# Q, K and V weights fetched into a resident SBUF buffer during the first FFN block, with the attention prologue reordered around it

A Trainium2 kernel in raw Bass, reviewed for correctness before it was run.

## The reference

~~~python
import numpy as np
import jax
import jax.numpy as jnp
def _softmax(x, axis=-1):
    return jax.nn.softmax(x, axis=axis)
def _gelu(x):
    return jax.nn.gelu(x, approximate=True)
def _silu(x):
    return jax.nn.silu(x)
def _sigmoid(x):
    return jax.nn.sigmoid(x)
def _layernorm(x, axis=-1, eps=1e-05):
    m = jnp.mean(x, axis=axis, keepdims=True)
    v = jnp.var(x, axis=axis, keepdims=True)
    return (x - m) / jnp.sqrt(v + eps)
def _scatter_add(tgt, idx, src, axis=0):
    return tgt.at[idx].add(src)
def _segment_sum(src, seg, n):
    return jax.ops.segment_sum(src, seg, n)
kernel_name = 'mk_macaron_d1_jaxref_r8_f1ea65'
def setup_inputs(seed: int=0):
    np.random.seed(seed)
    _w = jnp.asarray
    def _L0_attn_setup():
        import jax, jax.numpy as jnp
        import numpy as np
        B, S, D_MODEL = (4, 256, 128)
        NUM_HEADS, HEAD_DIM = (16, 64)
        EPS = 1e-06
        key = jax.random.key(seed)
        ks = jax.random.split(key, 6)
        hd = NUM_HEADS * HEAD_DIM
        scale_in = 1.0 / np.sqrt(D_MODEL)
        scale_hd = 1.0 / np.sqrt(hd)
        return {'x': jax.random.normal(ks[0], (B, S, D_MODEL), dtype=jnp.float32), 'w_q': jax.random.normal(ks[1], (D_MODEL, hd), dtype=jnp.float32) * scale_in, 'w_k': jax.random.normal(ks[2], (D_MODEL, hd), dtype=jnp.float32) * scale_in, 'w_v': jax.random.normal(ks[3], (D_MODEL, hd), dtype=jnp.float32) * scale_in, 'w_proj': jax.random.normal(ks[4], (hd, D_MODEL), dtype=jnp.float32) * scale_hd, 'b_proj': jax.random.normal(ks[5], (D_MODEL,), dtype=jnp.float32) * 0.01, 'ln_gamma': jnp.ones((D_MODEL,), dtype=jnp.float32), 'ln_beta': jnp.zeros((D_MODEL,), dtype=jnp.float32)}
    _L0_attn_in = _L0_attn_setup()
    def _L0_ffn_setup():
        import jax, jax.numpy as jnp
        import numpy as np
        BLOCK = 16
        _GRID = jnp.array([0.0, 0.5, 1.0, 1.5, 2.0, 3.0, 4.0, 6.0], dtype=jnp.float32)
        _MID = jnp.array([0.25, 0.75, 1.25, 1.75, 2.5, 3.5, 5.0], dtype=jnp.float32)
        def fp4_quant_dequant(x):
            shape = x.shape
            xb = x.reshape(shape[:-1] + (shape[-1] // BLOCK, BLOCK))
            scale = jnp.max(jnp.abs(xb), axis=-1, keepdims=True) / 6.0
            scale = jnp.maximum(scale, jnp.float32(1e-12))
            xn = xb / scale
            idx = jnp.searchsorted(_MID, jnp.abs(xn))
            q = _GRID[idx] * jnp.sign(xn) * scale
            return q.reshape(shape)
        def fp4_linear(x, w):
            xq = fp4_quant_dequant(x)
            wq = fp4_quant_dequant(w)
            return jnp.einsum('bsk,nk->bsn', xq, wq)
        key = jax.random.key(seed)
        k1, k2, k3, k4 = jax.random.split(key, 4)
        H, I = (128, 352)
        x = jax.random.normal(k1, (4, 512, H), dtype=jnp.float32)
        w_gate = jax.random.normal(k2, (I, H), dtype=jnp.float32) * 0.02
        w_up = jax.random.normal(k3, (I, H), dtype=jnp.float32) * 0.02
        w_down = jax.random.normal(k4, (H, I), dtype=jnp.float32) * 0.02
        return {'x': x, 'w_gate': w_gate, 'w_up': w_up, 'w_down': w_down}
    _L0_ffn_in = _L0_ffn_setup()
    _d = {'L0_attn_x': _L0_attn_in['x'], 'L0_attn_w_q': _L0_attn_in['w_q'], 'L0_attn_w_k': _L0_attn_in['w_k'], 'L0_attn_w_v': _L0_attn_in['w_v'], 'L0_attn_w_proj': _L0_attn_in['w_proj'], 'L0_attn_b_proj': _L0_attn_in['b_proj'], 'L0_attn_ln_gamma': _L0_attn_in['ln_gamma'], 'L0_attn_ln_beta': _L0_attn_in['ln_beta'], 'L0_ffn_w_gate': _L0_ffn_in['w_gate'], 'L0_ffn_w_up': _L0_ffn_in['w_up'], 'L0_ffn_w_down': _L0_ffn_in['w_down']}
    _x0 = _d['L0_attn_x']
    _d['L0_attn_x'] = jax.random.normal(jax.random.fold_in(jax.random.key(seed), 1), (16, 512, 128), dtype=_x0.dtype)
    del _x0
    return _d
def reference(L0_attn_x, L0_attn_w_q, L0_attn_w_k, L0_attn_w_v, L0_attn_w_proj, L0_attn_b_proj, L0_attn_ln_gamma, L0_attn_ln_beta, L0_ffn_w_gate, L0_ffn_w_up, L0_ffn_w_down):
    def _L0_attn_ref(x, w_q, w_k, w_v, w_proj, b_proj, ln_gamma, ln_beta):
        import jax, jax.numpy as jnp
        import numpy as np
        B, S, D_MODEL = (4, 256, 128)
        NUM_HEADS, HEAD_DIM = (16, 64)
        EPS = 1e-06
        def split_heads(t):
            b, s, _ = t.shape
            return t.reshape(b, s, NUM_HEADS, HEAD_DIM).transpose(0, 2, 1, 3)
        q = split_heads(x @ w_q)
        k = split_heads(x @ w_k)
        v = split_heads(x @ w_v)
        scale = HEAD_DIM ** (-0.5)
        attn = jnp.einsum('bnqd,bnkd->bnqk', q, k) * scale
        attn = jax.nn.softmax(attn, axis=-1)
        o = jnp.einsum('bnqk,bnkd->bnqd', attn, v)
        o = o.transpose(0, 2, 1, 3).reshape(x.shape[0], x.shape[1], NUM_HEADS * HEAD_DIM)
        y = o @ w_proj + b_proj + x
        mean = jnp.mean(y, axis=-1, keepdims=True)
        var = jnp.var(y, axis=-1, keepdims=True)
        y = (y - mean) * jax.lax.rsqrt(var + EPS) * ln_gamma + ln_beta
        return y
    def _L0_ffn_ref(x, w_gate, w_up, w_down):
        import jax, jax.numpy as jnp
        import numpy as np
        BLOCK = 16
        _GRID = jnp.array([0.0, 0.5, 1.0, 1.5, 2.0, 3.0, 4.0, 6.0], dtype=jnp.float32)
        _MID = jnp.array([0.25, 0.75, 1.25, 1.75, 2.5, 3.5, 5.0], dtype=jnp.float32)
        def fp4_quant_dequant(x):
            shape = x.shape
            xb = x.reshape(shape[:-1] + (shape[-1] // BLOCK, BLOCK))
            scale = jnp.max(jnp.abs(xb), axis=-1, keepdims=True) / 6.0
            scale = jnp.maximum(scale, jnp.float32(1e-12))
            xn = xb / scale
            idx = jnp.searchsorted(_MID, jnp.abs(xn))
            q = _GRID[idx] * jnp.sign(xn) * scale
            return q.reshape(shape)
        def fp4_linear(x, w):
            xq = fp4_quant_dequant(x)
            wq = fp4_quant_dequant(w)
            return jnp.einsum('bsk,nk->bsn', xq, wq)
        gate = fp4_linear(x, w_gate)
        y = fp4_linear(x, w_up)
        h = jax.nn.silu(gate) * y
        return fp4_linear(h, w_down)
    x = L0_attn_x
    x = x + 0.5 * _L0_ffn_ref(_layernorm(x, axis=-1), L0_ffn_w_gate, L0_ffn_w_up, L0_ffn_w_down)
    x = x + _L0_attn_ref(_layernorm(x, axis=-1), L0_attn_w_q, L0_attn_w_k, L0_attn_w_v, L0_attn_w_proj, L0_attn_b_proj, L0_attn_ln_gamma, L0_attn_ln_beta)
    x = x + 0.5 * _L0_ffn_ref(_layernorm(x, axis=-1), L0_ffn_w_gate, L0_ffn_w_up, L0_ffn_w_down)
    return x
_drawn_inputs = setup_inputs
def setup_inputs(seed=0):
    import zlib
    import numpy as np
    out = dict(_drawn_inputs(seed))
    spreads = {'L0_attn_ln_gamma': (1.0, 0.2), 'L0_attn_ln_beta': (0.0, 0.1)}
    factors = {'L0_attn_b_proj': 8.0,
     'L0_ffn_w_gate': 7.721,
     'L0_ffn_w_up': 7.578,
     'L0_ffn_w_down': 7.614}
    for name, (base, spread) in spreads.items():
        noise = np.random.default_rng([zlib.crc32(name.encode()), seed]).standard_normal(out[name].shape)
        drawn = base * np.exp(spread * noise) if base else spread * noise
        out[name] = jnp.asarray(drawn.astype(out[name].dtype))
    for name, factor in factors.items():
        out[name] = (out[name] * factor).astype(out[name].dtype)
    return out
~~~

## The kernel before

This version passed the check below.

Parts that the change does not touch are left out, as marked.

~~~python
from contextlib import ExitStack
import concourse.bass as bass
from concourse import mybir
F32 = mybir.dt.float32
F32R = mybir.dt.float32r
I32 = mybir.dt.int32
ALU = mybir.AluOpType
ACT = mybir.ActivationFunctionType
AX = mybir.AxisListType
B, S, D = 16, 512, 128
NH, HD = 16, 64
PAIRS = NH // 2
NP = B * PAIRS
FF = 352
T = S // 128
BLK = 16
XB = D // BLK
HB = FF // BLK
FP = 384
FT = FP // 128
EXP_BITS = 0x40800000
ALPHA = 0.75 * 2.0 ** 22
BETA = 1.5 * 2.0 ** 22
SIXTH = 1.0 / 6.0
SIXTH_TIE = (1.0 + 2.0 ** -22) / 6.0
class Mem:
    def __init__(self, nc, ctx):
        self.nc, self.ctx = nc, ctx
    def sb(self, name, shape, dt=F32):
        return self.ctx.enter_context(self.nc.sbuf_tensor(name, shape, dt))
    def ps(self, name, shape):
        return self.ctx.enter_context(self.nc.psum_tensor(name, shape, F32))
    def sem(self, name):
        return self.ctx.enter_context(self.nc.semaphore(name))
# ... lines 35 to 38 left out
class Norms:
# ... lines 40 to 56 left out
    def moments(self, nc, dve, c, groups, i, slots, eps):
# ... lines 58 to 60 left out
        v.tensor_tensor(mv[:, 0, :], stats[:, :, 1], stats[:, :, 4], ALU.add)
        v.tensor_tensor(mv[:, 1, :], stats[:, :, 1], stats[:, :, 4], ALU.subtract)
        v.tensor_tensor(mv[:, 2, :], stats[:, :, 2], stats[:, :, 5], ALU.add).then_inc(self.mom, 1)
        dve.wait_ge(self.mom, 3 * c + 1)
# ... lines 65 to 88 left out
class Quant:
# ... lines 90 to 118 left out
    def exponents(self, nc, dve, c, i, n):
        dve.wait_ge(self.scaled, c + 1)
        nc.vector.tensor_scalar(self.magic[i][:, 0:n * BLK].bitcast(I32), self.val[i][:, 0:n * BLK].bitcast(I32),
                                EXP_BITS, None, ALU.bitwise_and).then_inc(self.exps, 1)
    def magics(self, nc, act, c, i, n):
        act.wait_ge(self.exps, c + 1)
        nc.scalar.activation(self.magic[i][:, 0:n * BLK], self.magic[i][:, 0:n * BLK], ACT.Copy,
                             scale=ALPHA, bias=BETA).then_inc(self.s_magic, 1)
    def add(self, nc, dve, c, i, n):
        dve.wait_ge(self.s_magic, c + 1)
        nc.vector.tensor_tensor(self.val[i][:, 0:n * BLK], self.val[i][:, 0:n * BLK], self.magic[i][:, 0:n * BLK],
                                ALU.add).then_inc(self.added, 1)
    def subtract(self, nc, dve, c, i, n):
        dve.wait_ge(self.added, c + 1)
        nc.vector.tensor_tensor(self.val[i][:, 0:n * BLK], self.val[i][:, 0:n * BLK], self.magic[i][:, 0:n * BLK],
                                ALU.subtract).then_inc(self.grid, 1)
    def rescale(self, nc, pool, c, dst, i, n):
        pool.wait_ge(self.grid, c + 1)
        val, scale = self.val[i][:, 0:n * BLK], self.scale[i][:, 0:n]
        if len(dst.shape) == 3:
            val, scale = blocks(val), per_block(scale, n)
        else:
            t = dst.shape[1]
            val = val.rearrange("p (t b i) -> p t b i", t=t, i=BLK)
            scale = scale.rearrange("p (t b i) -> p t b i", t=t, i=1).broadcast_to([128, t, n // t, BLK])
        nc.gpsimd.tensor_tensor(dst, val, scale, ALU.mult).then_inc(self.quant, 1)
def make_program(nc, x_in, w_q, w_k, w_v, w_proj, b_proj, gamma_in, beta_in, w_gate, w_up, w_down, out):
    v, a, g, pe_ = nc.vector, nc.scalar, nc.gpsimd, nc.tensor
    x_g = x_in.rearrange("b (t p) d -> b p t d", p=128)
    out_g = out.rearrange("b (t p) d -> b p t d", p=128)
    with ExitStack() as whole:
        mem = Mem(nc, whole)
        ident = mem.sb("ident", [128, 128])
        neg_half = mem.sb("neg_half", [128, 2 * T])
        gamma = mem.sb("gamma", [128, D])
        beta = mem.sb("beta", [128, D])
        bproj = mem.sb("bproj", [128, D])
        wguT = mem.sb("wguT", [128, 2, FP])
        wdT = mem.sb("wdT", [128, FT, D])
        x1 = nc.dram_tensor("x1", (B, 128, T * D), F32, kind="Internal").ap()
        Y = mem.sb("Y", [128, B, T * D])
        xhT = mem.sb("xhT", [128, B * S])
        s_ident = mem.sem("s_ident")
        s_const = mem.sem("s_const")
        s_wraw = mem.sem("s_wraw")
        def there(n, count):
            return not isinstance(n, int) or 0 <= n < count
        def wait(eng, sem, count):
            if not isinstance(count, int) or count > 0:
                eng.wait_ge(sem, count)
        def ffn_block(last):
            tag = "L" if last else "F"
            LAG_N, LAG_A, LAG_H, LAG_B, LAG_C = (0, 1, 2, 3, 4) if last else (4, 0, 1, 2, 3)
            LOOP = range(3, B // 2)
            with ExitStack() as scope:
                m = Mem(nc, scope)
                two = range(2)
                xin = [m.sb(f"{tag}xin{i}", [128, T * D]) for i in two]
                x1in = [m.sb(f"{tag}x1in{i}", [128, T * D]) for i in two]
                xn = [m.sb(f"{tag}xn{i}", [128, T * D]) for i in two]
                xm = [m.sb(f"{tag}xm{i}", [128, T * D]) for i in two]
                xq = [m.sb(f"{tag}xq{i}", [128, T * D]) for i in two]
                xqT = [m.sb(f"{tag}xqT{i}", [128, S]) for i in two]
                sg = [m.sb(f"{tag}sg{i}", [128, FF]) for i in two]
                h = [m.sb(f"{tag}h{i}", [128, T * FF]) for i in two]
                q = [m.sb(f"{tag}q{i}", [128, T, FP]) for i in two]
# ... lines 185 to 193 left out
                EPS = (1e-5, 1e-6 if last else 1e-5)
# ... lines 195 to 217 left out
                NW = FT * FP
# ... lines 219 to 232 left out
                    for j in range(LOOP.stop, LOOP.stop + 2):
                        body(j)
                def slots(tA, tN):
                    return [0] * tA + [1] * tN
                def stage(j, par, lag):
                    return 2 * j + par - lag, (par - lag) % 2
                with nc.Block() as block:
                    @block.sync
                    def _(sp):
                        if not last:
                            wraw = h[1][:, 0:NW].rearrange("p (k f) -> p k f", k=3)
                            sp.wait_ge(s_pad, 1)
                            for k, w in enumerate((w_gate, w_up)):
                                sp.dma_start(wraw[:, k, 0:256].rearrange("p (t d) -> p t d", t=2),
                                             w[0:256, :].rearrange("(t p) d -> p t d", p=128)).then_inc(s_wraw, 16)
                                sp.dma_start(wraw[0:FF - 256, k, 256:384], w[256:FF, :]).then_inc(s_wraw, 16)
                            sp.dma_start(wraw[:, 2, 0:FF], w_down).then_inc(s_wraw, 16)
                            for i in two:
                                sp.dma_start(tiles(xin[i][:, :]), x_g[i]).then_inc(s_x[i], 16)
                            for dst, src in ((gamma, gamma_in), (beta, beta_in), (bproj, b_proj)):
                                sp.dma_start(dst[:, :], src.rearrange("(a d) -> a d", a=1).broadcast_to([128, D])).then_inc(s_const, 16)
                            for c in range(B):
                                sp.dma_start(tiles(Y[:, c, :]), x_g[c]).then_inc(s_xy, 16)
                            sp.wait_ge(s_const, 48)
                            sp.wait_ge(s_xy, 16 * B)
                        else:
                            for i in two:
                                sp.dma_start(x1in[i][:, :], x1[i]).then_inc(s_x[i], 16)
                        def step(j, par):
                            c, i = stage(j, par, 0)
                            if there(c + 2, B) and there(c, B):
                                if last:
                                    sp.wait_ge(s_x2, c + 1)
                                    sp.dma_start(x1in[i][:, :], x1[bass.ds(c + 2, 1)].rearrange("o p n -> (o p) n")).then_inc(s_x[i], 16)
                                else:
                                    sp.wait_ge(norms.out[0], c + 1)
                                    sp.dma_start(tiles(xin[i][:, :]),
                                                 x_g[bass.ds(c + 2, 1)].rearrange("o p t d -> (o p) t d")).then_inc(s_x[i], 16)
                            c, i = stage(j, par, LAG_C)
                            if there(c, B):
                                sp.wait_ge(s_res, c + 1)
                                if last:
                                    sp.dma_start(out_g[bass.ds(c, 1)].rearrange("o p t d -> (o p) t d"),
                                                 tiles(xout[i][:, :])).then_inc(s_out[i], 16)
                                else:
                                    sp.dma_start(x1[bass.ds(c, 1)].rearrange("o p n -> (o p) n"),
                                                 xout[i][:, :]).then_inc(s_out[i], 16)
# ... lines 280 to 291 left out
                    def _(dve):
                        if not last:
# ... lines 294 to 298 left out
                            qh.add(nc, dve, 0, 1, NW // BLK)
                            qh.subtract(nc, dve, 0, 1, NW // BLK)
                        else:
                            dve.wait_ge(s_const, 48)
                        def step(j, par):
# ... lines 304 to 348 left out
                            if tB:
                                qh.subtract(nc, dve, cB + W0, iB, k)
                            hidden(2)
                            if tN and last:
# ... lines 353 to 358 left out
                            if tA:
                                qx.add(nc, dve, cA, iA, T * XB)
                                qx.subtract(nc, dve, cA, iA, T * XB)
                            if tN and last:
                                dve.wait_ge(s_bet, cN + 1)
# ... lines 364 to 367 left out
                    def _(pool):
                        if not last:
                            g.memset(h[1][:, :], 0.0).then_inc(s_pad, 1)
                            g.memset(ident[:, :], 0.0).then_inc(s_ident, 1)
                            g.memset(neg_half[:, :], -0.5).then_inc(s_ident, 1)
                            pool.wait_ge(s_ident, 2)
                            g.affine_select(out=ident[:, :], in_=ident[:, :], compare_op=ALU.not_equal, fill=1.0,
                                            base=0, pattern=[[-1, 128]], channel_multiplier=1).then_inc(s_ident, 1)
                            qh.divide(nc, pool, 0, blocks(h[1][:, 0:NW]), 1, NW // BLK)
# ... lines 377 to 403 left out
                    @block.scalar
                    def _(act):
                        if not last:
                            qh.magics(nc, act, 0, 1, NW // BLK)
                            for k in range(3):
                                act.wait_ge(s_wT_ps, k + 1)
                                src = (pT, pD, pH[0])[k]
                                dst = wguT[:, k, :] if k < 2 else wdT[:, :, :].rearrange("p t d -> p (t d)")
                                a.activation(dst, src[:, 0:FP], ACT.Copy, scale=1.0 if k < 2 else 0.5).then_inc(s_wT, 1)
                        def step(j, par):
                            (cN, iN), (cA, iA), (cH, iH), (cB, iB), (cC, iC) = (
                                stage(j, par, lag) for lag in (LAG_N, LAG_A, LAG_H, LAG_B, LAG_C))
                            tN, tA, tH, tB, tC = (there(c, B) for c in (cN, cA, cH, cB, cC))
                            def silu(t):
                                if tH:
                                    act.wait_ge(s_gu, 4 * cH + t + 1)
                                    wait(act, s_h, 4 * cH + t - 1)
                                    a.activation(sg[t % 2][:, :], pGU[:, t % 2, 0, 0:FF], ACT.Silu).then_inc(s_silu, 1)
                            def transposed(tt):
                                if tC:
                                    for t in tt:
                                        act.wait_ge(s_hqT_ps, 4 * cC + t + 1)
                                        a.activation(hqT[iC][:, :, t * 128:(t + 1) * 128],
                                                     pH[t % 2][:, 0:FP].rearrange("p (c k) -> p c k", c=FT),
                                                     ACT.Copy).then_inc(s_hqT, 1)
                            transposed(range(T))
                            if tH:
                                act.wait_ge(s_xqT_ps, cH + 1)
                                a.activation(xqT[iH][:, :], pT[:, :], ACT.Copy).then_inc(s_xqT, 1)
                            silu(0)
                            if tB:
                                qh.magics(nc, act, cB + W0, iB, T * HB)
                            if tA:
                                act.wait_ge(norms.sh, 2 * j + par + 1)
                                norms.apply(nc, 0, par, xn[iA][:, :], xin[iA][:, :])
                                if last:
                                    a.activation(y_of(cA), xin[iA][:, :], ACT.Copy).then_inc(s_x2y, 1)
                            silu(1)
                            if tN:
                                if not last:
                                    wait(act, s_y, cN - 1)
                                if not tA:
                                    act.wait_ge(norms.sh, 2 * j + par + 1)
                                norms.apply(nc, 1, par, xm[iN][:, :], y_of(cN) if last else xout[iN][:, :])
                            silu(2)
                            if tC:
                                act.wait_ge(s_down, cC + 1)
                                wait(act, s_out[iC], 16 * (j + (par - LAG_C - iC) // 2))
                                a.activation(xout[iC][:, :], pD[:, :], ACT.Copy).then_inc(s_res, 1)
                            silu(3)
                            if tA:
                                qx.magics(nc, act, cA, iA, T * XB)
                            if tN and not last:
                                act.wait_ge(s_nT_ps, cN + 1)
                                a.activation(xhT[:, bass.ds(cN * S, S)], pT[:, :], ACT.Copy).then_inc(s_nT, 1)
                        steps(act, step)
                    @block.tensor
                    def _(pe):
                        def tr(dst, src):
                            return pe_.transpose(dst, src, ident[:, :])
                        if not last:
                            pe.wait_ge(s_ident, 3)
# ... lines 466 to 473 left out
                        def step(j, par):
# ... lines 475 to 500 left out
                            gate_up((0, 1))
                            if tC:
                                if last:
                                    pe.wait_ge(s_x2y, cC + 1)
                                elif isinstance(cC, int) and cC == 0:
                                    pe.wait_ge(s_xy, 16 * B)
                                wait(pe, s_res, cC)
                                pe_.matmul(pD[:, :], ident[:, :], y_of(cC), start=True, stop=False)
                                for t in range(T):
                                    pe.wait_ge(s_hqT, 4 * cC + t + 1)
                                    for c in range(FT):
                                        ins = pe_.matmul(pD[:, t * 128:(t + 1) * 128], hqT[iC][:, c, t * 128:(t + 1) * 128],
                                                         wdT[:, c, :], start=False, stop=t == T - 1 and c == FT - 1)
                                ins.then_inc(s_down, 1)
                            gate_up((2, 3))
                            if tN and not last:
                                pe.wait_ge(norms.out[1], cN + 1)
                                pe.wait_ge(s_xqT, min(cH + 1, B) if isinstance(cH, int) else cH + 1)
                                for t in range(T):
                                    ins = tr(pT[:, t * 128:(t + 1) * 128], xm[iN][:, t * 128:(t + 1) * 128])
                                ins.then_inc(s_nT_ps, 1)
                        steps(pe, step)
        ffn_block(False)
        attention(nc, w_q, w_k, w_v, w_proj, ident, xhT, Y)
        ffn_block(True)
def attention(nc, w_q, w_k, w_v, w_proj, ident, xhT, Y):
    v, a, g, pe_ = nc.vector, nc.scalar, nc.gpsimd, nc.tensor
    NX = 2 * NP
    KT = S // 128
    UNITS = KT * NX
    LOOP = range(2, NP // 2)
    SCALE = float(HD) ** -0.5
    VC = HD + 1
    PC = D + 1
    def there(n, count):
        return not isinstance(n, int) or 0 <= n < count
    def wait(eng, sem, count):
        if not isinstance(count, int) or count > 0:
            eng.wait_ge(sem, count)
    def steps(eng, body):
        for j in range(LOOP.start):
            body(j)
        with eng.Fori(LOOP.start, LOOP.stop) as j:
            body(j)
        body(LOOP.stop)
    def half(hd):
        return slice(64 * hd, 64 * hd + 64)
    with ExitStack() as scope:
        m = Mem(nc, scope)
        W = m.sb("W", [128, PAIRS, 3, 2, 128], F32R)
        wst = [m.sb(f"wst{i}", [128, 3, 2, 128], F32R) for i in range(2)]
        wpa = m.sb("wpa", [VC, NH, PC])
        ones = m.sb("ones", [128, 1])
        xf = [m.sb(f"xf{i}", [128, S]) for i in range(2)]
        xc = [m.sb(f"xc{i}", [128, 2, S], F32R) for i in range(2)]
        QA = [m.sb(f"QA{i}", [128, 2, S], F32R) for i in range(2)]
        QB = [m.sb(f"QB{i}", [128, 2, S], F32R) for i in range(2)]
        KA = [m.sb(f"KA{i}", [128, 2, S], F32R) for i in range(2)]
        KB = [m.sb(f"KB{i}", [128, 2, S], F32R) for i in range(2)]
        VA = [m.sb(f"VA{i}", [128, KT, 2, VC], F32R) for i in range(2)]
        VB = [m.sb(f"VB{i}", [128, KT, 2, VC], F32R) for i in range(2)]
        E = [m.sb(f"E{i}", [128, S]) for i in range(4)]
        EH = [m.sb(f"EH{i}", [128, S], F32R) for i in range(4)]
        EL = [m.sb(f"EL{i}", [128, S], F32R) for i in range(4)]
        OT = [m.sb(f"OT{i}", [VC, S]) for i in range(2)]
        nmax = [m.sb(f"nmax{i}", [128, KT]) for i in range(2)]
        rcp = m.sb("rcp", [128, 4, 2])
        pS = [m.ps(f"pS{i}", [128, S]) for i in range(2)]
        pX = [m.ps(f"pX{i}", [128, S]) for i in range(2)]
        pO = m.ps("pO", [128, S])
        pM = m.ps("pM", [128, S])
        pY = m.ps("pY", [128, 2, 256])
        pR = m.ps("pR", [128, 128])
        s_raw = m.sem("s_raw")
        s_wp = m.sem("s_wp")
        s_whi = m.sem("s_whi")
        s_wsplit = m.sem("s_wsplit")
        s_one = m.sem("s_one")
        s_wpa = m.sem("s_wpa")
        s_zero = m.sem("s_zero")
        s_ones = m.sem("s_ones")
        s_wst = [m.sem(f"s_wst{i}") for i in range(2)]
        s_xf = [m.sem(f"s_xf{i}") for i in range(2)]
        s_xhi = m.sem("s_xhi")
        s_xc = m.sem("s_xc")
        s_q = m.sem("s_q")
        s_k = m.sem("s_k")
        s_v = m.sem("s_v")
        s_qhi = m.sem("s_qhi")
        s_khi = m.sem("s_khi")
        s_vhi = m.sem("s_vhi")
        s_qlo = m.sem("s_qlo")
        s_klo = m.sem("s_klo")
        s_vlo = m.sem("s_vlo")
        s_xs = m.sem("s_xs")
        s_max = m.sem("s_max")
        s_mrow = m.sem("s_mrow")
        s_mcopy = m.sem("s_mcopy")
        s_scores = m.sem("s_scores")
        s_exp = m.sem("s_exp")
        s_eh = m.sem("s_eh")
        s_el = m.sem("s_el")
        s_pv = m.sem("s_pv")
        s_ot = m.sem("s_ot")
        s_proj = m.sem("s_proj")
        s_rcp = m.sem("s_rcp")
        s_y = m.sem("s_yadd")
        raw = E + xf
        with nc.Block() as block:
            @block.sync
            def _(sp):
                for k, w in enumerate((w_q, w_k, w_v)):
                    for c in range(2):
                        sp.dma_start(raw[2 * k + c][:, :], w[:, c * 512:c * 512 + 512]).then_inc(s_raw, 16)
                sp.wait_ge(s_wpa, 1)
                sp.dma_start(wpa[0:HD, :, 0:D], w_proj.rearrange("(h p) d -> p h d", p=HD)).then_inc(s_wp, 16)
                sp.wait_ge(s_wsplit, 6)
                for i in range(2):
                    sp.dma_start(wst[i][:, :, :, :].bitcast(F32), W[:, i, :, :, :].bitcast(F32)).then_inc(s_wst[i], 16)
                    sp.dma_start(xf[i][:, :], xhT[:, 0:S]).then_inc(s_xf[i], 16)
                sp.wait_ge(s_wp, 16)
                with sp.Fori(0, NP // 2 - 1) as j:
                    for par in range(2):
                        i = 2 * j + par
                        sp.wait_ge(s_v, i + 1)
                        sp.dma_start(wst[par][:, :, :, :].bitcast(F32),
                                     W[:, bass.ds((i + 2) % PAIRS, 1), :, :, :]
                                     .rearrange("p o k h n -> p (o k) h n").bitcast(F32)).then_inc(s_wst[par], 16)
                        sp.wait_ge(s_xc, i + 1)
                        sp.dma_start(xf[par][:, :], xhT[:, bass.ds(((j + 1) // 4) * S, S)]).then_inc(s_xf[par], 16)
            @block.gpsimd
            def _(pool):
                g.memset(ones[:, :], 1.0).then_inc(s_one, 1)
                pool.wait_ge(s_one, 1)
                def split_hi(i, k, par):
                    pool.wait_ge(s_xf[par], 16 * k)
                    wait(pool, s_v, i - 1)
                    g.tensor_tensor(xc[par][:, 0, :], xf[par][:, :], ones[:, :].broadcast_to([128, S]),
                                    ALU.mult).then_inc(s_xhi, 1)
                def split_lo(i, par):
                    pool.wait_ge(s_xhi, i + 1)
                    g.tensor_tensor(xc[par][:, 1, :], xf[par][:, :], xc[par][:, 0, :].bitcast(F32),
                                    ALU.subtract).then_inc(s_xc, 1)
                split_hi(0, 1, 0)
                split_lo(0, 0)
                def body(j):
                    for par in range(2):
                        i = 2 * j + par
                        for s in range(8):
                            n = 8 * (i - 1) + s
                            if there(n - 1, UNITS):
                                u = (s - 1) % 4
                                pool.wait_ge(s_eh, n)
                                g.tensor_tensor(EL[u][:, :], E[u][:, :], EH[u][:, :].bitcast(F32),
                                                ALU.subtract).then_inc(s_el, 1)
                            if s == 1 and there(i + 1, NP):
                                split_hi(i + 1, j + 1 + par, 1 - par)
                            if s == 5 and there(i + 1, NP):
                                split_lo(i + 1, 1 - par)
                for j in range(LOOP.start):
                    body(j)
                with pool.Fori(LOOP.start, LOOP.stop - 1) as j:
                    body(j)
                body(LOOP.stop - 1)
                body(LOOP.stop)
            @block.scalar
            def _(act):
                for k in range(3):
                    for c in range(2):
                        act.wait_ge(s_raw, 96)
                        a.activation(W[:, 4 * c:4 * c + 4, k, 0, :], raw[2 * k + c][:, :].rearrange("p (j n) -> p j n", n=128),
                                     ACT.Copy).then_inc(s_whi, 1)
                def body(j):
                    for par in range(2):
                        i = 2 * j + par
                        for s in range(8):
                            n = 8 * (i - 1) + s
                            x = 2 * (i - 1) + s // 4
                            if s == 1 and there(i, NP):
                                act.wait_ge(s_q, i + 1)
                                for hd in range(2):
                                    a.activation(QA[par][half(hd), hd, :], pM[half(hd), :], ACT.Copy,
                                                 scale=SCALE).then_inc(s_qhi, 1)
                            if s == 2 and there(i, NP):
                                for hd in range(2):
                                    act.wait_ge(s_qhi, 4 * i + 1 + hd)
                                    a.activation(QB[par][half(hd), hd, :], QA[par][half(hd), hd, :].bitcast(F32),
                                                 ACT.Copy).then_inc(s_qhi, 1)
                            if s % 4 == 2 and there(x - 1, NX):
                                act.wait_ge(s_pv, 4 * x)
                                wait(act, s_proj, 2 * x - 4)
                                a.activation(OT[(s // 4 + 1) % 2][:, :], pO[0:VC, :], ACT.Copy).then_inc(s_ot, 1)
                            if s in (4, 5) and there(i, NP):
                                act.wait_ge(s_k, i + 1)
                                hd = s - 4
                                for to in (half(hd), half(1 - hd)):
                                    a.activation(KA[par][to, hd, :], pM[half(hd), :], ACT.Copy).then_inc(s_khi, 1)
                            if s == 7 and there(i, NP):
                                act.wait_ge(s_v, i + 1)
                                a.activation(VA[par][:, :, :, 0:HD],
                                             pM[:, :].rearrange("p (t h d) -> p t h d", t=KT, h=2),
                                             ACT.Copy).then_inc(s_vhi, 1)
                            if there(n, UNITS):
                                act.wait_ge(s_scores, n + 1)
                                wait(act, s_el, n - 3)
                                a.activation(E[s % 4][:, :], pS[s % 2][:, :], ACT.Exp).then_inc(s_exp, 1)
                            if s % 4 == 3 and there(x + 1, NX):
                                hd = (s // 4 + 1) % 2
                                to = QB[1 - par if s == 3 else par]
                                act.wait_ge(s_mrow, x + 2)
                                row = 64 * (1 - hd)
                                for t in range(KT):
                                    ins = a.activation(to[row:row + KT, hd, t * 128:(t + 1) * 128], pR[0:KT, :], ACT.Copy,
                                                       scale=ident[0:KT, t:t + 1])
                                ins.then_inc(s_mcopy, 1)
                steps(act, body)
            @block.vector
            def _(dve):
                v.memset(wpa[:, :, :], 0.0).then_inc(s_zero, 1)
                dve.wait_ge(s_zero, 1)
                v.memset(wpa[HD:VC, :, D:PC], 1.0).then_inc(s_wpa, 1)
                for i in range(2):
                    for t in (QB[i], KB[i]):
                        v.memset(t[:, :, :].bitcast(F32), 0.0).then_inc(s_zero, 1)
                    v.memset(VA[i][:, :, :, HD:VC].bitcast(F32), 1.0)
                    v.memset(VB[i][:, :, :, HD:VC].bitcast(F32), 0.0)
                dve.wait_ge(s_zero, 5)
                for i in range(2):
                    for hd in range(2):
                        row = 64 * (1 - hd)
                        v.memset(KB[i][row:row + KT, hd, :].bitcast(F32), 1.0).then_inc(s_ones, 1)
                for k in range(3):
                    for c in range(2):
                        dve.wait_ge(s_whi, 2 * k + c + 1)
                        v.tensor_tensor(W[:, 4 * c:4 * c + 4, k, 1, :], raw[2 * k + c][:, :].rearrange("p (j n) -> p j n", n=128),
                                        W[:, 4 * c:4 * c + 4, k, 0, :].bitcast(F32), ALU.subtract).then_inc(s_wsplit, 1)
                def lo_parts(s_hi, count, s_lo, hi, dst, swap, scale):
                    dve.wait_ge(s_hi, count)
                    for hd in range(2):
                        ins = v.scalar_tensor_tensor(dst[half(1 - hd if swap else hd), hd, :], pM[half(hd), :], scale,
                                                     hi[half(hd), hd, :].bitcast(F32), ALU.mult, ALU.subtract)
                    ins.then_inc(s_lo, 1)
                def body(j):
                    for par in range(2):
                        i = 2 * j + par
                        for s in range(8):
                            n = 8 * (i - 1) + s
                            x = 2 * (i - 1) + s // 4
                            c = 2 * (x - 2) + s % 4 // 2
                            b = 2 * (s // 4) + s % 4 // 2
                            def maximum(x, t):
                                if there(x + 1, NX):
                                    dve.wait_ge(s_xs, 4 * (x + 1) + t + 1)
                                    wait(dve, s_mrow, x)
                                    v.tensor_reduce(nmax[(s // 4 + 1) % 2][:, t:t + 1], pX[t % 2][:, :], AX.X, ALU.max,
                                                    negate=True).then_inc(s_max, 1)
                            if s % 4 == 1:
                                maximum(x, 0)
                            if there(n - 1, UNITS):
# ... lines 760 to 783 left out
                            if s == 7 and there(i, NP):
                                dve.wait_ge(s_vhi, i + 1)
                                v.tensor_tensor(VB[par][:, :, :, 0:HD],
                                                pM[:, :].rearrange("p (t h d) -> p t h d", t=KT, h=2),
                                                VA[par][:, :, :, 0:HD].bitcast(F32), ALU.subtract).then_inc(s_vlo, 1)
                steps(dve, body)
            @block.tensor
            def _(pe):
                def split_product(out, w, x):
                    for n, (k, l) in enumerate(((0, 0), (0, 1), (1, 0))):
                        ins = pe_.matmul(out, w[k], x[l], start=n == 0, stop=n == 2)
                    return ins
# ... lines 796 to 831 left out
                def shift_rows(s, x):
                    if there(x + 1, NX):
                        pe.wait_ge(s_max, 4 * (x + 2))
                        wait(pe, s_mcopy, x + 1)
                        pe_.transpose(pR[0:KT, :], nmax[(s // 4 + 1) % 2][:, :], ident[:, :]).then_inc(s_mrow, 1)
                def project(s, x):
                    c = 2 * (x - 2) + s % 4 // 2
# ... lines 839 to 843 left out
                    for t in range(2):
                        q0 = (2 * (s % 4 // 2) + t) * 128
                        ins = pe_.matmul(pY[:, t, 0:PC], OT[s // 4][:, q0:q0 + 128],
                                         wpa[:, bass.ds((x - 2) % NH, 1), :].rearrange("p o d -> p (o d)"),
                                         start=True, stop=True)
                    ins.then_inc(s_proj, 1)
                def body(j):
                    for par in range(2):
                        i = 2 * j + par
                        xs = [xc[par][:, k, :] for k in range(2)]
                        for s in range(8):
# ... lines 855 to 872 left out
                            if s == 0 and there(i, NP):
                                pe.wait_ge(s_wst[par], 16 * (j + 1))
                                pe.wait_ge(s_xc, i + 1)
                                wait(pe, s_vlo, i)
                                split_product(pM[:, :], [wst[par][:, 0, k, :] for k in range(2)], xs).then_inc(s_q, 1)
                            if s == 3 and there(i, NP):
                                pe.wait_ge(s_qlo, i + 1)
                                split_product(pM[:, :], [wst[par][:, 1, k, :] for k in range(2)], xs).then_inc(s_k, 1)
                            if s == 6 and there(i, NP):
                                pe.wait_ge(s_klo, i + 1)
                                pe.wait_ge(s_khi, 4 * i + 4)
                                for t in range(KT):
                                    ins = split_product(pM[:, t * 128:(t + 1) * 128],
                                                        [xc[par][:, k, t * 128:(t + 1) * 128] for k in range(2)],
                                                        [wst[par][:, 2, k, :] for k in range(2)])
                                ins.then_inc(s_v, 1)
                steps(pe, body)
_INS = ["L0_attn_x", "L0_attn_w_q", "L0_attn_w_k", "L0_attn_w_v", "L0_attn_w_proj", "L0_attn_b_proj",
        "L0_attn_ln_gamma", "L0_attn_ln_beta", "L0_ffn_w_gate", "L0_ffn_w_up", "L0_ffn_w_down"]
def kernel(**inputs):
# ... lines 893 to 898 left out
    for name in _INS:
        arr = _np.ascontiguousarray(inputs[name])
        arrays[f"in_{name}"] = arr
        args.append(nc.dram_tensor(f"in_{name}", arr.shape, _mybir.dt.from_np(arr.dtype), kind="ExternalInput").ap())
    args.append(nc.dram_tensor("out_0", (B, S, D), _mybir.dt.float32, kind="ExternalOutput").ap())
# ... lines 904 to 907 left out
~~~

## The change

The change hides the load of the three attention projection weights behind the first FFN block. The sync engine queues one whole-matrix DMA per weight into a resident `w_raw` buffer, so attention no longer borrows `E` and `xf` as staging. The hi/lo split then takes three wide operations per engine instead of six. It runs first on the scalar and vector engines, so that the `wst` copies and the first Q product start sooner, with the constant fills following on the vector engine.

~~~diff
--- before.py
+++ after.py
@@ -157,8 +157,10 @@
         wdT = mem.sb("wdT", [128, FT, D])
         x1 = nc.dram_tensor("x1", (B, 128, T * D), F32, kind="Internal").ap()
         Y = mem.sb("Y", [128, B, T * D])
         xhT = mem.sb("xhT", [128, B * S])
+        w_raw = mem.sb("w_raw", [128, 3, NH * HD])
+        s_raw = mem.sem("s_raw")
         s_ident = mem.sem("s_ident")
         s_const = mem.sem("s_const")
         s_wraw = mem.sem("s_wraw")
         def there(n, count):
@@ -252,8 +254,10 @@
                             for dst, src in ((gamma, gamma_in), (beta, beta_in), (bproj, b_proj)):
                                 sp.dma_start(dst[:, :], src.rearrange("(a d) -> a d", a=1).broadcast_to([128, D])).then_inc(s_const, 16)
                             for c in range(B):
                                 sp.dma_start(tiles(Y[:, c, :]), x_g[c]).then_inc(s_xy, 16)
+                            for k, w in enumerate((w_q, w_k, w_v)):
+                                sp.dma_start(w_raw[:, k, :], w).then_inc(s_raw, 16)
                             sp.wait_ge(s_const, 48)
                             sp.wait_ge(s_xy, 16 * B)
                         else:
                             for i in two:
@@ -520,11 +524,11 @@
                                     ins = tr(pT[:, t * 128:(t + 1) * 128], xm[iN][:, t * 128:(t + 1) * 128])
                                 ins.then_inc(s_nT_ps, 1)
                         steps(pe, step)
         ffn_block(False)
-        attention(nc, w_q, w_k, w_v, w_proj, ident, xhT, Y)
+        attention(nc, w_raw, s_raw, w_proj, ident, xhT, Y)
         ffn_block(True)
-def attention(nc, w_q, w_k, w_v, w_proj, ident, xhT, Y):
+def attention(nc, w_raw, s_raw, w_proj, ident, xhT, Y):
     v, a, g, pe_ = nc.vector, nc.scalar, nc.gpsimd, nc.tensor
     NX = 2 * NP
     KT = S // 128
     UNITS = KT * NX
@@ -570,9 +574,8 @@
         pO = m.ps("pO", [128, S])
         pM = m.ps("pM", [128, S])
         pY = m.ps("pY", [128, 2, 256])
         pR = m.ps("pR", [128, 128])
-        s_raw = m.sem("s_raw")
         s_wp = m.sem("s_wp")
         s_whi = m.sem("s_whi")
         s_wsplit = m.sem("s_wsplit")
         s_one = m.sem("s_one")
@@ -604,21 +607,18 @@
         s_ot = m.sem("s_ot")
         s_proj = m.sem("s_proj")
         s_rcp = m.sem("s_rcp")
         s_y = m.sem("s_yadd")
-        raw = E + xf
         with nc.Block() as block:
             @block.sync
             def _(sp):
-                for k, w in enumerate((w_q, w_k, w_v)):
-                    for c in range(2):
-                        sp.dma_start(raw[2 * k + c][:, :], w[:, c * 512:c * 512 + 512]).then_inc(s_raw, 16)
+                for i in range(2):
+                    sp.dma_start(xf[i][:, :], xhT[:, 0:S]).then_inc(s_xf[i], 16)
+                sp.wait_ge(s_wsplit, 3)
+                for i in range(2):
+                    sp.dma_start(wst[i][:, :, :, :].bitcast(F32), W[:, i, :, :, :].bitcast(F32)).then_inc(s_wst[i], 16)
                 sp.wait_ge(s_wpa, 1)
                 sp.dma_start(wpa[0:HD, :, 0:D], w_proj.rearrange("(h p) d -> p h d", p=HD)).then_inc(s_wp, 16)
-                sp.wait_ge(s_wsplit, 6)
-                for i in range(2):
-                    sp.dma_start(wst[i][:, :, :, :].bitcast(F32), W[:, i, :, :, :].bitcast(F32)).then_inc(s_wst[i], 16)
-                    sp.dma_start(xf[i][:, :], xhT[:, 0:S]).then_inc(s_xf[i], 16)
                 sp.wait_ge(s_wp, 16)
                 with sp.Fori(0, NP // 2 - 1) as j:
                     for par in range(2):
                         i = 2 * j + par
@@ -664,13 +664,12 @@
                 body(LOOP.stop - 1)
                 body(LOOP.stop)
             @block.scalar
             def _(act):
+                act.wait_ge(s_raw, 48)
                 for k in range(3):
-                    for c in range(2):
-                        act.wait_ge(s_raw, 96)
-                        a.activation(W[:, 4 * c:4 * c + 4, k, 0, :], raw[2 * k + c][:, :].rearrange("p (j n) -> p j n", n=128),
-                                     ACT.Copy).then_inc(s_whi, 1)
+                    a.activation(W[:, :, k, 0, :], w_raw[:, k, :].rearrange("p (j n) -> p j n", n=128),
+                                 ACT.Copy).then_inc(s_whi, 1)
                 def body(j):
                     for par in range(2):
                         i = 2 * j + par
                         for s in range(8):
@@ -715,8 +714,12 @@
                                 ins.then_inc(s_mcopy, 1)
                 steps(act, body)
             @block.vector
             def _(dve):
+                for k in range(3):
+                    dve.wait_ge(s_whi, k + 1)
+                    v.tensor_tensor(W[:, :, k, 1, :], w_raw[:, k, :].rearrange("p (j n) -> p j n", n=128),
+                                    W[:, :, k, 0, :].bitcast(F32), ALU.subtract).then_inc(s_wsplit, 1)
                 v.memset(wpa[:, :, :], 0.0).then_inc(s_zero, 1)
                 dve.wait_ge(s_zero, 1)
                 v.memset(wpa[HD:VC, :, D:PC], 1.0).then_inc(s_wpa, 1)
                 for i in range(2):
@@ -728,13 +731,8 @@
                 for i in range(2):
                     for hd in range(2):
                         row = 64 * (1 - hd)
                         v.memset(KB[i][row:row + KT, hd, :].bitcast(F32), 1.0).then_inc(s_ones, 1)
-                for k in range(3):
-                    for c in range(2):
-                        dve.wait_ge(s_whi, 2 * k + c + 1)
-                        v.tensor_tensor(W[:, 4 * c:4 * c + 4, k, 1, :], raw[2 * k + c][:, :].rearrange("p (j n) -> p j n", n=128),
-                                        W[:, 4 * c:4 * c + 4, k, 0, :].bitcast(F32), ALU.subtract).then_inc(s_wsplit, 1)
                 def lo_parts(s_hi, count, s_lo, hi, dst, swap, scale):
                     dve.wait_ge(s_hi, count)
                     for hd in range(2):
                         ins = v.scalar_tensor_tensor(dst[half(1 - hd if swap else hd), hd, :], pM[half(hd), :], scale,
~~~

## The check

The check is the build for the chip, then a run in the instruction-level simulator with its race detector on. The run must end, and the outputs must be finite and agree with the reference within bounds. The ways it can end:

A. it passes
B. a data race: two accesses to the same memory (SBUF, PSUM or DRAM) that nothing orders, a PSUM bank conflict among them
C. a semaphore race: a wait that different increments can meet, or an increment or clear that is not ordered with a wait and can change what the wait sees
D. deadlock or hang: instructions wait on each other for ever, whether the build finds the cycle, the simulator stops, or the run times out
E. NaN or inf turns up in an output or on the way
F. wrong values: finite, but they differ from the reference by more than the check allows
G. a read of memory that was never written or still holds another tile's data, or an access out of bounds
H. the build refuses the kernel: no space, an operand or instruction that the hardware rules do not allow, or a check of the builder such as low-precision accumulation
I. the chip stops the program with an error

## The review, before the run

**SBUF space.** `w_raw` adds 3·1024·4 = 12288 bytes per partition. The outer scope becomes about 84.5 kB and the attention tiles sum to about 121.1 kB, so roughly 205.6 kB in all. The Trainium skill (SBUF page) gives about 208 KiB, or 212992 bytes, as usable. The visible FFN tiles need about 51 kB, so that scope likely also fits. PSUM use is unchanged.

**w_raw.** Three DMAs of 16 on `s_raw` give 48, and `act.wait_ge(s_raw, 48)` needs all of them. The semaphore now lives in the outer scope, as `s_const` already does across blocks. The vector engine reads `w_raw` only after `dve.wait_ge(s_whi, k + 1)`, which comes from ACT after its wait. Nothing rewrites the buffer.

**Shapes.** `W[:, :, k, 0, :]` and the rearranged `w_raw[:, k, :]` are both [128, 8, 128]. The column mapping equals the old two halves, and the numerics are the same.

**Counts.** `s_whi` reaches 3 and `s_wsplit` reaches 3, and the visible waits match. The chain s_raw → ACT → DVE → SP → `wst` → PE has no cycle. `s_wpa` comes from DVE without needing SP.

**xf.** It is loaded once at the start, and its loop reuse is still guarded by `sp.wait_ge(s_xc, i + 1)`. `xhT` was written in the previous block. The old prologue already overwrote reused memory immediately after that block, so the boundary must order it.

**wpa.** The DMA still waits on `s_wpa`, and the second memset still waits on the first.

**DVE order against the other engines.** This place deserves the least trust. Formerly the memsets of `QB`, `KB`, `VA` and `VB` preceded the six splits. The count `s_wsplit` = 6 therefore implied that the memsets had finished. That knowledge passed through SP's `wst` DMA, `s_wst`, the PE's Q product and `s_q` to ACT. Now the splits come first, and `s_wsplit` = 3 says nothing about the memsets.

Each tile that the memsets touch, in the first trip:
- `KA` is not memset. The K product waits on `s_qlo`, which DVE raises after the memsets, so the K writes are ordered.
- `VA` columns 0:HD are disjoint from the memset columns, and the V product waits on `s_klo`.
- `QB[1]` is safe, because the Q product of i = 1 waits on `s_vlo` ≥ 1.
- `QB[0]` is exposed. DVE does `v.memset(t[:, :, :].bitcast(F32), 0.0)` over the whole tile. At i = 0, s = 2, ACT writes `QB[par][half(hd), hd, :]` after waiting only on `s_qhi`, which ACT itself increments.

ACT's only outside knowledge at that write, beyond `s_raw`, is `s_q` ≥ 1. The PE's visible waits before it are `s_wst[0]` ≥ 16 and `s_xc` ≥ 1, and `wait(pe, s_vlo, i)` emits nothing for i = 0. None of them reaches the memset. ACT has no wait on `s_zero` or `s_ones`.

In time the memset probably lands first. DVE needs about 3.5 µs for the `wpa` and `QB[0]` fills. ACT's write follows a DMA of about 3 µs, three matmuls and two activations. Values may therefore come out right, but this is a write-after-write pair across engines with no ordering, which a happens-before detector reports.

One thing could close the gap. A hidden PE line might wait on `s_ones` ≥ 4 before the first Q product. Such a wait more naturally belongs to the score matmuls that read `KB`, which come after the exposed write.

The smallest repair is an ACT wait on `s_zero` ≥ 5 before its first `QB` write, or doing the fills before the splits.

Chances: A 0.32, B 0.56, C 0.03, D 0.02, E 0.01, F 0.02, G 0.01, H 0.03, I 0.00.

Forecast: B

## The result

The version failed with a data race.

~~~text
RaceCondition: Single-core race (core 0)
WRITE(QB0) without proper synchronization with prior op WRITE(QB0) which is DVE instruction #601, but this WRITE is only synchronized with DVE instructions through #598.
Prior Instruction I-2673 : DVE Memset out=[dt.float32@QB0_set:[[1024, 128], [1, 1024]]] mode=Const constant=0  update:S[s_zero]++1
Current Instruction I-2227 : ACT Activation wait:S[s_qhi]>=1 out=[dt.float32r@QB0_set:[[1024, 64], [1, 512]]] in=[dt.float32@QA0_set:[[1024, 64], [1, 512]], 0, 1, 0] func=ActivationFunctionType.Copy  update:S[s_qhi]++1
~~~

## The repair

A later version passed the same check. Against the failing version:

~~~diff
--- before.py
+++ after.py
@@ -675,18 +675,20 @@
                         for s in range(8):
                             n = 8 * (i - 1) + s
                             x = 2 * (i - 1) + s // 4
                             if s == 1 and there(i, NP):
                                 act.wait_ge(s_q, i + 1)
                                 for hd in range(2):
                                     a.activation(QA[par][half(hd), hd, :], pM[half(hd), :], ACT.Copy,
                                                  scale=SCALE).then_inc(s_qhi, 1)
                             if s == 2 and there(i, NP):
+                                if isinstance(i, int) and i == 0:
+                                    act.wait_ge(s_ones, 4)
                                 for hd in range(2):
                                     act.wait_ge(s_qhi, 4 * i + 1 + hd)
                                     a.activation(QB[par][half(hd), hd, :], QA[par][half(hd), hd, :].bitcast(F32),
                                                  ACT.Copy).then_inc(s_qhi, 1)
                             if s % 4 == 2 and there(x - 1, NX):
                                 act.wait_ge(s_pv, 4 * x)
                                 wait(act, s_proj, 2 * x - 4)
                                 a.activation(OT[(s // 4 + 1) % 2][:, :], pO[0:VC, :], ACT.Copy).then_inc(s_ot, 1)
                             if s in (4, 5) and there(i, NP):
@@ -726,18 +728,19 @@
                     for t in (QB[i], KB[i]):
                         v.memset(t[:, :, :].bitcast(F32), 0.0).then_inc(s_zero, 1)
                     v.memset(VA[i][:, :, :, HD:VC].bitcast(F32), 1.0)
                     v.memset(VB[i][:, :, :, HD:VC].bitcast(F32), 0.0)
                 dve.wait_ge(s_zero, 5)
                 for i in range(2):
                     for hd in range(2):
                         row = 64 * (1 - hd)
                         v.memset(KB[i][row:row + KT, hd, :].bitcast(F32), 1.0).then_inc(s_ones, 1)
+                dve.wait_ge(s_ones, 4)
                 def lo_parts(s_hi, count, s_lo, hi, dst, swap, scale):
                     dve.wait_ge(s_hi, count)
                     for hd in range(2):
                         ins = v.scalar_tensor_tensor(dst[half(1 - hd if swap else hd), hd, :], pM[half(hd), :], scale,
                                                      hi[half(hd), hd, :].bitcast(F32), ALU.mult, ALU.subtract)
                     ins.then_inc(s_lo, 1)
                 def body(j):
                     for par in range(2):
                         i = 2 * j + par
~~~

## Which parts matter

Each of these was run through the same check:

- only the part of the repair at lines 684 to 684 (from `for hd in range(2):`) of the failing version: passed the check
- only the part of the repair at lines 735 to 735 (from `def lo_parts(s_hi, count, s_lo, hi, dst, swap, scale):`) of the failing version: failed with a data race, as before

## Why

The fault lies in moving the weight split ahead of the constant fills on the vector engine. Nothing about `QB` itself was edited. What changed is what the semaphore `s_wsplit` says about it.

**Before the change.** DVE filled `wpa`, `QB`, `KB`, `VA` and `VB`. It then passed `dve.wait_ge(s_zero, 5)`: one count from the first `wpa` fill and four from `QB` and `KB`. Only after that did it run the six splits. SP waited for `s_wsplit` 6 before the `wst` copies, PE waited on `s_wst[par]` before the Q product, and ACT waited on `s_q`. So the fill of `QB[0]` was ordered before ACT's write by a chain that never named `QB`.

**After the change.** The three splits come first, and SP goes on at `sp.wait_ge(s_wsplit, 3)`. The chain s_wsplit → SP → `s_wst[0]` → PE → `s_q` → ACT still exists, but it now ends at the third split. The fills come later in DVE's program.

**The two instructions.** The prior one is the DVE fill `v.memset(t[:, :, :].bitcast(F32), 0.0).then_inc(s_zero, 1)` with t = `QB[0]`. It covers 128 partitions by 1024 elements, as the message prints. The current one is ACT's copy of `QA` into `QB[par][half(hd), hd, :]`. Its wait is 4·i + 1 + hd, and the printed value of 1 gives i = 0, hd = 0. That wait is on `s_qhi`, which ACT raises itself, so it brings no knowledge of DVE.

**The tool's numbers.** The printed ACT instruction carries its wait inside it. If DVE's waits are likewise folded into instructions, counting back from #601 gives the `wpa[HD:VC, ...]` fill as #600, the first `wpa` fill as #599 and the third split as #598. That matches "only synchronized with DVE instructions through #598": ACT knows the splits and nothing beyond. It also shows that no PE line left out above carried a wait that would have closed the gap.

**The repair.** The part that matters is `act.wait_ge(s_ones, 4)` at i = 0, before the first `QB` write. On its own it passed the check. In the code shown, DVE raises `s_ones` only from the four `KB` row fills, which follow `dve.wait_ge(s_zero, 5)`. So `s_ones` at 4 implies that the zero fills of both `QB` and both `KB` tiles have completed. This is a true ordering edge and not a silencing of the checker. It cannot close a cycle: DVE's fills wait only on DVE's own `s_zero` and, through the splits before them, on `s_whi`. ACT raises `s_whi` before its main body.

The wait is needed only once, since the fills happen once and ACT's later instructions follow it.

The other part, `dve.wait_ge(s_ones, 4)` on the vector engine, failed with the race as before when applied alone. It orders DVE against itself and tells ACT nothing before its first `QB` write. It has nothing to do with this failure, and whether it serves another purpose is not settled.

An ACT wait on `s_zero` ≥ 5 at the same place, or putting the fills back before the splits, should also order the pair. Both are not run. No run shows whether the failing version's output values would have been right.

## On a chip

It could do harm: the Trainium skill's page "Trainium Architecture — The Big Picture" says that engines run in parallel and synchronise only through semaphores, so a late fill would replace ACT's copy in `QB[0]` with zeros and spoil the first scores. By estimate from the code and the skill's timings, the fill needs about 3.5 µs after the splits, while ACT's write sits behind a DMA of about 3 µs, three matmuls and two activations. The fill would therefore probably land first, by a small margin that nothing guarantees and no run measured.

## The review in hindsight

The review forecast B and named the exact pair. The deciding step was to ask what the old count had implied beyond its name: "`s_wsplit` = 6 therefore implied that the memsets had finished", against "`s_wsplit` = 3 says nothing about the memsets". It then went through the tiles that ACT writes, `KA`, `VA` and `QB` (its list leaves out the filled tiles `KB` and `VB`), and found only `QB[0]` exposed, with ACT's wait at s = 2 being one that ACT itself increments.

It left one way out open, that a hidden PE line might wait on `s_ones` before the first Q product. The message closed that by showing ACT ordered only through the last split. The review also kept apart the likely timing and the missing order, and so did not let a plausible "the memset lands first" decide the forecast.

Its suggested repair, an ACT wait on `s_zero` ≥ 5, stands in the same place as the one that passed but uses a different semaphore. That variant is not run.

## What to carry to other kernels

When work is moved earlier on one engine, list everything that came before the old semaphore increment, because other engines may have relied on all of it through a chain of waits. For each instruction that now falls behind the increment, find the first access to its tile by every other engine and name the wait that orders the two. A wait on a semaphore that only the waiting engine raises tells it nothing new about another engine. In the runs here, the later writer's wait on the initialising engine removed the race, and the initialising engine's wait on itself did not.
